# A change to a kernel

A Trainium2 kernel in raw Bass. Each change is traced through the code before it is run; then its result is given, and at the end why.

## The inputs

From the reference program:

~~~python
kernel_name = 'mk_lm_tower_d2_tok_ids512_r4_a0b03f'
~~~

The reference program's inputs, by name, type and shape:

~~~text
x: int32 [4, 512]
itok_BS_0_4999: int32 [4, 512]
fside_BS_numeric_value: float32 [4, 512]
mask_BS_i1_0: int32 [4, 512]
L0_tok_event_table: float32 [5000, 128]
L0_tok_value_table: float32 [1250, 128]
L0_tok_w1: float32 [1, 64]
L0_tok_b1: float32 [64]
L0_tok_w2: float32 [64, 128]
L0_tok_b2: float32 [128]
L0_attn_Wq: float32 [128, 128]
L0_attn_bq: float32 [128]
L0_attn_Wk: float32 [128, 128]
L0_attn_bk: float32 [128]
L0_attn_Wv: float32 [128, 128]
L0_attn_bv: float32 [128]
L0_attn_Wo: float32 [128, 128]
L0_attn_bo: float32 [128]
L0_ffn_Wq: float32 [128, 1024]
L0_ffn_bq: float32 [1024]
L0_ffn_keys: float32 [8, 2, 64, 64]
L0_ffn_w_down: float32 [4096, 128]
L0_ffn_w_up: float32 [4096, 128]
L1_attn_w_q: float32 [128, 512]
L1_attn_w_k: float32 [128, 512]
L1_attn_w_v: float32 [128, 512]
L1_attn_w_out: float32 [512, 128]
L1_attn_b_out: float32 [128]
L1_ffn_gate_weight: float32 [128, 16]
L1_ffn_w1: float32 [16, 128, 128]
L1_ffn_b1: float32 [16, 128]
L1_ffn_w2: float32 [16, 128, 128]
L1_ffn_b2: float32 [16, 128]
~~~

## The kernel

This version passes the check below. Parts that the changes do not touch are left out, as marked.

~~~python
import concourse.bass as bass
from concourse import mybir
from contextlib import ExitStack
def tower(nc, x_idx, val_idx, num_rows, mask_idx, event_table, value_table, tok_w1, tok_b1, tok_w2b2,
          a0_wqkv, a0_bqkv, a0_wo, a0_bo, pk_wqT, pk_bq, pk_keys, pk_down, pk_up,
          a1_wq, a1_wk, a1_wv, a1_wo, a1_bo, moe_gate, moe_w1, moe_b1, moe_w2, moe_b2, out):
    F32, F16, F32R = mybir.dt.float32, mybir.dt.float16, mybir.dt.float32r
    I32, U32, U16 = mybir.dt.int32, mybir.dt.uint32, mybir.dt.uint16
    ALU, ACT, AX = mybir.AluOpType, mybir.ActivationFunctionType, mybir.AxisListType
    ds = bass.ds
    P = 128
    B, S, D = 4, 512, 128
    TPB = S // P
    NT = B * TPB
    EPS = 1e-5
    HD = tok_w1.shape[0]
    H = 8
    UNITS = H * TPB
    DH0 = D // H
    AUG = 32
    HPG = P // AUG
    DH1 = 64
    NK, TOP = 64, 8
    HK = H * TOP
    NU, NV = 128, 32
    HALF = P // 2
    GT = 16
    GP = HALF // GT
    T2 = HALF // 2
    P_UNIT = 1024.0
    NG = NV // 4
    IG = 4
    NE, CAP = 16, S // 16 * 2
    EP = 32
    EMB = (0, 4, 5, 6)
    VD, VP = GP - 1, GP + 1
    LOGITS = (0, 1, 6)
    KEY_BANKS = (1, 2, 3, 0)
    FIRST_QKV = (4, 5, 6, 7)
    DRAIN_QKV = (7, 6, 0, 1)
    EARLY_GATHERS = 13
    KT_EARLY = 4
    GATED = 10
    with ExitStack() as ctx:
        def sb(name, shape, dt=F32):
            return ctx.enter_context(nc.sbuf_tensor(name, shape, dt))
        def sem(name):
            return ctx.enter_context(nc.semaphore(name))
        bank = [ctx.enter_context(nc.psum_tensor(f"bank{i}", [P, 512], F32))[:, :] for i in range(2)]
        quad = ctx.enter_context(nc.psum_tensor("quad", [P, 4, 512], F32))
        bank += [quad[:, i, :] for i in range(4)]
        bank += [ctx.enter_context(nc.psum_tensor(f"bank{i}", [P, 512], F32))[:, :] for i in (6, 7)]
        uvpT16 = bank[7].bitcast(F16)[:, 256:256 + 4 * P].rearrange("p (n t) -> p n t", n=4)
        h = sb("h", [P, NT * D])
        ident = sb("ident", [P, P])
        ones = sb("ones", [P, P])
        table_out = sb("table_out", [1, 2])
        mhalf = sb("mhalf", [P, TPB])
        def h_tile(t):
            return h[:, ds(t * D, D)]
        stats = sb("stats", [P, TPB, 6])
        mv = sb("mv", [P, TPB, 2])
        veps = sb("veps", [P, TPB])
# ... lines 64 to 83 left out
        class Scope:
            def __init__(self):
                self.stack = ExitStack()
            def sb(self, name, shape, dt=F32):
                return self.stack.enter_context(nc.sbuf_tensor(name, shape, dt))
            def close(self):
                self.stack.close()
# ... lines 91 to 101 left out
                    self.rspread = sc.sb(n + "_rspread", [P, TPB, HPG, AUG])
                    self.rT = sc.sb(n + "_rT", [P, S])
                else:
                    self.en = sc.sb(n + "_en", [P, 3, S])
                    self.rowsum = sc.sb(n + "_rowsum", [P, 4])
                    self.rrec = sc.sb(n + "_rrec", [P, 4])
        num_b, tanhT = wd_t[0:HD, 0:B * S], wd_t[0:HD + 1, B * S:2 * B * S]
        ev_rows, vv_rows = wu_t[:, 0:NT * D], wu_t[:, NT * D:2 * NT * D]
        idx_e = sb("idx_e", [P, NT], I32)
        idx_v = sb("idx_v", [P, NT], I32)
        mask_i = sb("mask_i", [P, NT], I32)
        mask_f = sb("mask_f", [P, NT])
        w1c = sb("w1c", [HD, 1])
        b1c = sb("b1c", [HD, 1])
        sB = Scope()
        mB = AttentionMemory("a0", sB, 1, True)
        oT0 = sB.sb("oT0", [P, H // HPG, S])
        qkv0 = sB.sb("qkv0", [P, TPB, 3 * D])
        q_aug = sB.sb("q_aug", [P, TPB * H, AUG])
        k_aug = sB.sb("k_aug", [P, TPB * H, AUG])
        q_st = sB.sb("q_st", [P, TPB * H, 4, AUG])
        k_st = sB.sb("k_st", [P, TPB * H, 2, 2, AUG])
        HALF_UNITS = UNITS // 2
        R_BANK = (7, 2)
        st0 = sB.sb("st0", [P, 12, TPB, H])
        dev, dev2, k2, q2 = [q_st[:, :, n, 0:DH0].rearrange("p (h j) d -> p j h d", j=TPB) for n in range(4)]
        q4 = qkv0[:, :, 0:D].rearrange("p j (h d) -> p j h d", h=H)
        k4 = qkv0[:, :, D:2 * D].rearrange("p j (h d) -> p j h d", h=H)
        key_load = q_st[:].rearrange("p n q a -> p (n q a)")
        wqT_s, keys_s, bqb_s = [key_load[:, n * 1024:(n + 1) * 1024].rearrange("p (h d) -> p h d", h=H) for n in range(3)]
        qa = q_aug[:].rearrange("p (h j) a -> p j h a", j=TPB)
        ka = k_aug[:].rearrange("p (h j) a -> p j h a", j=TPB)
        both = [P, TPB * H // 2, 2, AUG]
        sB.close()
        sC = Scope()
        relu_in_t = sC.sb("relu_in", [P, 2, NV, P])
        vals_t = sC.sb("vals", [P, NV * P])
        vals = vals_t[:].rearrange("p (v t) -> p v t", v=NV)
        one_u = sC.sb("one_u", [P, T2, NU, 2], F16)
        one_v = sC.sb("one_v", [P, T2, NV, 2], F16)
        w_v = sC.sb("w_v", [P, T2, 2, 2, NV, 2], F16)
        g_sb = sC.sb("g_sb", [P, 3, GT * NV])
        sC.sb("attention_tail", [P, 1664])
        iota_u = sC.sb("iota_u", [P, NU, 2], F16)
        iota_v = sC.sb("iota_v", [P, NV, 2], F16)
        middle = sC.sb("middle", [P, 1])
        iota8 = sC.sb("iota8", [P, TOP, HK], F16)
# ... lines 149 to 166 left out
        def half(q):
            return slice(q * UNITS // 2, (q + 1) * UNITS // 2)
        def weigh_args(t, c, k, weights):
            tok = slice(c * GT + k * GT // 2, c * GT + (k + 1) * GT // 2)
            return (vals.rearrange("p v (q t) -> p v q t", q=2)[:, :, :, tok],
                    relu_in_t[:, t % 2].rearrange("p v (q t) -> p v q t", q=2)[:, :, :, tok],
                    weights.rearrange("p (t q v) -> p v q t", q=2, v=NV), ALU.mult)
        def xnT_tile(t):
            return xnT[:, (t % TPB) * P:(t % TPB + 1) * P]
# ... lines 176 to 180 left out
        QP = H // 2
# ... lines 182 to 208 left out
        emb_masked = sem("emb_masked")
        r_spread, rT_ps, rT_sb = sem("sums_spread"), sem("sumsT_in_psum"), sem("sumsT_in_sbuf")
        out_dma = sem("out_dma")
        class LN:
            def __init__(self, n):
                self.var = sem(n + "_var_ready")
                self.rstd = sem(n + "_rstd_ready")
                self.xn = sem(n + "_xn_ready")
                self.ps = sem(n + "_xnT_in_psum")
                self.sb = sem(n + "_xnT_in_sbuf")
        lnB, lnC, lnD, lnE = LN("lnB"), LN("lnC"), LN("lnD"), LN("lnE")
        class ATT:
            def __init__(self, n, mem, oT, group, scale):
# ... lines 222 to 228 left out
                self.tr = sem(n + "_expT_in_psum")
                self.hi = sem(n + "_expT_hi")
                self.lo = sem(n + "_expT_lo")
                self.pv = sem(n + "_pv_done")
                self.ots = sem(n + "_outT_in_sbuf")
                self.proj = sem(n + "_projected")
                self.add = sem(n + "_h_added")
        a0, a1 = ATT("a0", mB, oT0, HPG, 1.0), ATT("a1", mD, oT1, 1, DH1 ** -0.5)
        qkv_ps, qkv_sb = sem("qkv_in_psum"), sem("qkv_in_sbuf")
        squares, dev_rdy, k_aug_rdy = sem("squares"), sem("q_centred"), sem("k_aug_ready")
# ... lines 239 to 297 left out
        def _(pool):
            nc.gpsimd.memset(ident[:], 0.0)
            nc.gpsimd.memset(ones[:], 1.0)
            nc.gpsimd.memset(mhalf[:], -0.5)
            nc.gpsimd.memset(ones_r[:].bitcast(F32), 1.0)
            pool.drain()
            nc.gpsimd.affine_select(out=ident[:], in_=ident[:], compare_op=ALU.not_equal, fill=1.0, base=0,
                                    pattern=[[-1, P]], channel_multiplier=1).then_inc(consts, 1)
            def gather(first, stop):
                for n in range(first, stop):
                    t, (rows, idx, table) = n // 2, ((ev_rows, idx_e, event_table), (vv_rows, idx_v, value_table))[n % 2]
                    nc.gpsimd.indirect_dma_start(
                        out=rows[:, t * D:(t + 1) * D], out_offset=None, in_=table,
                        in_offset=bass.IndirectOffsetOnAxis(ap=idx[:, t:t + 1].bitcast(U32), axis=0)).then_inc(gath[t // TPB], 16)
            pool.wait_ge(ld_idx, 32)
            gather(0, EARLY_GATHERS)
            def rstd_step(ln, i, n):
                pool.wait_ge(ln.var, i + 1)
                nc.gpsimd.tensor_tensor(rstd[:, 0:n], veps[:, 0:n], mhalf[:, 0:n], ALU.pow).then_inc(ln.rstd, 1)
            def spread_sums(b, g):
                pool.wait_ge(a0.rc, 2 * b + g + 1)
                if not (isinstance(b, int) and b == 0 and g == 0):
                    pool.wait_ge(rT_ps, 2 * b + g)
                for_rows = [P, HPG, TPB, AUG]
                nc.gpsimd.tensor_tensor(mB.rspread[:].rearrange("p j a n -> p a j n"),
                                        mB.rrec[:, g * HALF_UNITS:(g + 1) * HALF_UNITS].rearrange("p (a j) -> p a j", j=TPB)
                                        .unsqueeze(3).to_broadcast(for_rows),
                                        ones[:, 0:AUG].unsqueeze(1).unsqueeze(1).to_broadcast(for_rows),
                                        ALU.mult).then_inc(r_spread, 1)
            def normalise(a, b):
                m = a.mem
                for s in range(UNITS):
                    pool.wait_ge(a.rc, b * UNITS + s + 1)
                    if s >= 3:
                        pool.wait_ge(a.tr, b * UNITS + s - 2)
                    nc.gpsimd.tensor_tensor(m.en[:, s % 3, :], m.e[:, s % 3, :],
                                            m.rrec[:, s % 4:s % 4 + 1].to_broadcast([P, S]),
                                            ALU.mult).then_inc(a.nr, 1)
# ... lines 336 to 346 left out
            nc.gpsimd.iota(iota8[:], [[1, TOP], [0, HK]], base=0, channel_multiplier=0,
                           allow_small_or_imprecise_dtypes=True)
            nc.gpsimd.tensor_copy(ident16[:], ident[:])
            nc.gpsimd.memset(middle[:], 0.5 - NV)
            pool.drain()
            nc.gpsimd.tensor_scalar(iota_v[:], iota_u[:, 0:NV], 0.5, None, ALU.add)
            nc.gpsimd.memset(psp[:], 0.0).then_inc(consts, 1)
            def weigh_second(t):
                for n, (c, k, slot) in enumerate(((0, 0, 2), (0, 1, 0), (1, 1, 1), (2, 1, 0), (3, 1, 1))):
                    pool.wait_ge(g_cp, t * VP + n + 1)
                    if n == 0:
                        pool.wait_ge(relu_rdy, (t + 1) * NG)
                        pool.wait_ge(onehot, (t + 1) * GP)
                    nc.gpsimd.tensor_tensor(*weigh_args(t, c, k, g_sb[:, slot, :])).then_inc(vals_pool, 1)
            def split_p(t):
                both = [P, 2, HK]
                pool.wait_ge(z_rdy, t + 1)
                nc.gpsimd.tensor_tensor(p32[:].rearrange("p (h k) -> p h k", h=H), pe_[:],
                                        pz[:, 2].unsqueeze(2).to_broadcast([P, H, TOP]), ALU.mult).then_inc(p_done, 1)
                pool.drain()
                if t:
                    pool.wait_ge(uvpT_ps, t)
                nc.gpsimd.tensor_copy(uvp[:, 2], p32[:].unsqueeze(1).to_broadcast(both))
                pool.drain()
                nc.gpsimd.tensor_tensor(uvp[:, 3], p32[:].unsqueeze(1).to_broadcast(both), uvp[:, 2],
                                        ALU.subtract).then_inc(p_split, 1)
            def normalise_xn(i):
                if i:
                    pool.wait_ge(lnC.ps, i * TPB)
                pool.drain()
                for j in range(TPB):
                    last = nc.gpsimd.tensor_scalar(xn[:, j, :], h_tile(i * TPB + j), mv[:, j, 0:1], rstd[:, j:j + 1],
                                                   ALU.subtract, ALU.mult)
                last.then_inc(lnC.xn, 1)
# ... lines 381 to 397 left out
        def _(act):
            def copy_xnT(ln, i, n=S, src=None, dst=None):
                act.wait_ge(ln.ps, i + 1)
                nc.scalar.copy(xnT[:, 0:n] if dst is None else dst,
                               bank[7][:, 0:n]).then_inc(ln.sb, 1)
            def copy_rT(b, g):
                act.wait_ge(rT_ps, 2 * b + g + 1)
                nc.scalar.copy(mB.rT[:], bank[R_BANK[g]][:, :]).then_inc(rT_sb, 1)
            def attention(a, b, next_ln=None, n=None, dst=None, tail=None, early_ln=None):
                m = a.mem
                def exp(s):
                    act.wait_ge(a.mx, b * UNITS + s + 1)
                    if s >= 3:
                        act.wait_ge(a.tr if a is a0 else a.nr, b * UNITS + s - 2)
                    sum_at = s if a is a0 else s % 4
                    nc.scalar.activation(m.e[:, s % 3, :], bank[LOGITS[s % 3]][:, :], ACT.Exp,
                                         bias=m.negmax[:, s % 4:s % 4 + 1],
                                         accum_out=m.rowsum[:, sum_at:sum_at + 1]).then_inc(a.ex, 1)
                def expT_hi(s):
                    hd, j = s // TPB, s % TPB
                    act.wait_ge(a.tr, b * UNITS + s + 1)
                    if j == 0 and hd >= 2:
                        act.wait_ge(a.pv, b * UNITS + TPB * (hd - 1))
                    nc.scalar.copy(m.eT[:, hd % 2, 0, :, j * P:(j + 1) * P],
                                   bank[2 + s % 2].rearrange("p (c n) -> p c n", c=TPB)).then_inc(a.hi, 1)
                def outT(g):
                    act.wait_ge(a.pv, b * UNITS + TPB * a.group * (g + 1))
                    nc.scalar.copy(a.oT[:, g, :], bank[4 + g % 2]).then_inc(a.ots, 1)
                for s in range(UNITS + 9):
                    if s < UNITS:
                        exp(s)
                    if 0 <= s - 3 < UNITS:
                        expT_hi(s - 3)
                    done = s - 8
                    if a is not a0 and done > 0 and done % (TPB * a.group) == 0:
                        outT(done // (TPB * a.group) - 1)
                    if a is a0 and s == HALF_UNITS + 5:
                        copy_rT(b, 0)
                    if s == UNITS + 4 and next_ln is not None:
                        copy_xnT(next_ln, b + 1 if n is None else n, dst=dst)
                    if s == UNITS - 2 and early_ln is not None:
                        copy_xnT(early_ln, b + 1)
                    if tail is not None:
                        tail(s)
            act.wait_ge(ld_tok, 80)
            for b in range(B):
                nc.scalar.activation(tanhT[0:HD, b * S:(b + 1) * S], num_b[:, b * S:(b + 1) * S], ACT.Tanh,
                                     bias=b1c[:, 0:1], scale=w1c[:, 0:1]).then_inc(tanh_done, 1)
            def copy_kT(b, n):
                act.wait_ge(augT_ps, b * 2 * H + n + 1)
                nc.scalar.copy(mB.kT[:, 0, n, :], bank[n % 4][:, :]).then_inc(augT_act, 1)
            def heads0(b, before=None):
                act.wait_ge(qkv_sb, b * TPB + TPB)
                nc.scalar.square(k2, k4).then_inc(squares, 1)
                nc.scalar.copy(ka[:, :, :, 0:DH0], k4)
                nc.scalar.activation(table_out[:, 0:1], ones[0:1, 0:1], ACT.Sqrt)
                if before is not None:
                    copy_rT(before, 1)
                act.wait_ge(dev_rdy, b + 1)
                nc.scalar.square(dev2, dev).then_inc(squares, 1)
                nc.scalar.square(q2, q4).then_inc(squares, 1)
                act.drain()
                act.wait_ge(k_aug_rdy, b + 1)
                nc.scalar.copy(k_st[:, half(0), :, 0, :].bitcast(F32R), k_aug[:, half(0)].unsqueeze(2).to_broadcast(both)).then_inc(st_hi, 1)
                act.wait_ge(sig2, b + 1)
# ... lines 463 to 482 left out
            act.wait_ge(consts, 1)
            copy_xnT(lnB, 0)
            for n in range(2):
                act.wait_ge(kw_ps, n + 1)
# ... lines 487 to 492 left out
            with act.Fori(0, B - 1) as b:
                attention(a0, b, early_ln=lnB)
                heads0(b + 1, b)
            def copy_xnT_tile(t):
                copy_xnT(lnC, t, P, dst=xnT_tile(t))
            def copy_scores(t):
                if t >= 2:
                    act.wait_ge(idx_rdy, t - 1)
                for q in range(2):
                    act.wait_ge(sc_ps, t * 2 + q + 1)
                    nc.scalar.copy(sc[:, t % 2, 4 * q:4 * q + 4].rearrange("p h a n -> p (h a n)"),
                                   bank[q][:, :]).then_inc(sc_sb, 1)
            def relu_inner(t, first, last):
                if first == 0 and t >= 2:
                    act.wait_ge(vals_rdy, (t - 1) * VD)
                    act.wait_ge(vals_pool, (t - 1) * VP)
                for g in range(first, last):
                    act.wait_ge(in_ps, t * NG + g + 1)
                    nc.scalar.activation(relu_in_t[:, t % 2, IG * g:IG * g + IG, :],
                                         bank[g % 2][:, :].rearrange("p (v t) -> p v t", v=IG),
                                         ACT.Relu, scale=1.0 / P_UNIT).then_inc(relu_rdy, 1)
            def expand_indices(t):
                act.wait_ge(idx_rdy, t + 1)
                if t:
                    act.wait_ge(ij_rdy, t)
                for s in range(2):
                    each = i8[:, :, s, :].rearrange("p h a -> p a h").unsqueeze(3).to_broadcast([P, TOP, H, TOP])
                    if s:
                        last = nc.scalar.activation(i8e[:, s], each, ACT.Identity, bias=middle[:, 0:1])
                    else:
                        nc.scalar.mul(i8e[:, s], each, 2.0)
                last.then_inc(i8e_rdy, 1)
            def softmax_exp(t):
                act.wait_ge(best, t + 1)
                nc.scalar.activation(pe_[:], pe_[:], ACT.Exp).then_inc(pexp, 1)
            def copy_uvpT(t):
                act.wait_ge(uvpT_ps, t + 1)
                if t >= 2:
                    act.wait_ge(onehot, (t - 1) * GP)
                for q in range(2):
                    rows = slice(q * HALF, (q + 1) * HALF)
                    src = uvpT16[rows, :, q * HALF:(q + 1) * HALF]
                    nc.scalar.copy(uv[rows, t % 2], src[:, 0:2])
                    last = nc.scalar.copy(psp[rows, t % 2, :, :, q, :].rearrange("p t k a -> p k t a"),
                                          src[:, 2:4].rearrange("p k (t a) -> p k t a", a=2))
                last.then_inc(uvpT_sb, 1)
            def copy_weights(t, first, last):
                for c in range(first, last):
                    act.wait_ge(g_ps, t * GP + c + 1)
                    if c == 0:
                        nc.scalar.copy(g_sb[:, 2, :], quad[:, 0, :]).then_inc(g_cp, 1)
                    if c >= 2:
                        act.wait_ge(vals_pool, t * VP + c)
                    nc.scalar.copy(g_sb[:, c % 2, :], quad[:, 2 * (c % 2) + 1, :]).then_inc(g_cp, 1)
            def first_scores(s):
                if s == UNITS + 4:
                    copy_xnT_tile(0)
                if s == UNITS + 6:
                    copy_scores(0)
            attention(a0, B - 1, tail=first_scores)
            copy_rT(B - 1, 1)
            copy_xnT_tile(1)
            copy_scores(1)
# ... lines 556 to 582 left out
            def heads1(b):
                for n in range(NP1):
                    act.wait_ge(p1_ps, b * NP1 + n + 1)
                    src = bank[n % 4][:, :]
                    if n < QP:
                        nc.scalar.mul(mD.qT[0:DH1, 2 * n, :], src[0:DH1, :], a1.scale)
                        nc.scalar.mul(mD.qT[DH1:P, 2 * n + 1, :], src[DH1:P, :], a1.scale).then_inc(p1_hi, 1)
                    elif n < QP + H:
                        nc.scalar.copy(mD.kT[:, 0, n - QP, :], src).then_inc(p1_hi, 1)
                    else:
                        nc.scalar.copy(mD.v[:, n - QP - H, :, 0:DH1],
                                       src.rearrange("p (h d) -> p h d", h=H)).then_inc(p1_hi, 1)
            copy_xnT(lnD, 0)
            heads1(0)
            with act.Fori(0, B - 1) as b:
# ... lines 598 to 600 left out
            for b in range(1, B):
                copy_xnT(lnE, b, dst=xnT_all[:, b * S:(b + 1) * S])
            act.wait_ge(lg_exp_in, 1)
            nc.scalar.activation(logit, logit, ACT.Exp).then_inc(lg_exp, 1)
            def gelu(b, e):
                act.wait_ge(hid_ps, b * NE + e + 1)
                if isinstance(b, int) and b == 0 and e < 2:
                    pass
                else:
                    act.wait_ge(y_ps, b * NE + e - 1)
                nc.scalar.activation(hidT[:, e % 2, :], bank[e % 2][:, :], ACT.Gelu_apprx_tanh,
                                     bias=b1e[:, e:e + 1]).then_inc(hid_sb, 1)
            def keep_y0(e):
                act.wait_ge(y_ps, e + 1)
                nc.scalar.copy(y0[:, e, :], bank[2 + e % 2]).then_inc(y0_sb, 1)
# ... lines 616 to 629 left out
        def _(dve):
            V = nc.vector
            def ln_stats(ln, first, n):
                for j in range(n):
                    V.bn_stats(stats[:, j, :], h_tile(first + j))
                dve.drain()
                for j in range(n):
                    V.bn_aggr(mv[:, j, :], stats[:, j, :])
                dve.drain()
                V.tensor_scalar(veps[:, 0:n], mv[:, 0:n, 1], EPS, None, ALU.add).then_inc(ln.var, 1)
            def ln_scale(ln, i, first, n):
                if ln is lnE and i:
                    dve.wait_ge(ln.ps, i)
                dve.wait_ge(ln.rstd, i + 1)
                for j in range(n):
                    last = V.tensor_scalar(xn[:, j, :], h_tile(first + j), mv[:, j, 0:1], rstd[:, j:j + 1],
                                           ALU.subtract, ALU.mult)
                last.then_inc(ln.xn, 1)
            def layer_norm(ln, i, first, n):
                ln_stats(ln, first, n)
                ln_scale(ln, i, first, n)
            def outT0(b, g):
                dve.wait_ge(rT_sb, 2 * b + g + 1)
                dve.wait_ge(a0.pv, b * UNITS + (g + 1) * HALF_UNITS)
                V.tensor_tensor(oT0[:, g, :], bank[4 + g % 2], mB.rT[:], ALU.mult).then_inc(a0.ots, 1)
            def attention(a, b, next_ln=None, n=None, early_ln=None, drained=None):
                m = a.mem
                n = b + 1 if n is None else n
                def rowmax(s):
                    dve.wait_ge(a.qk, b * UNITS + s + 1)
                    V.tensor_reduce(m.negmax[:, s % 4:s % 4 + 1], bank[LOGITS[s % 3]][:, :], AX.X, ALU.max,
                                    negate=True).then_inc(a.mx, 1)
                def invert(s):
                    dve.wait_ge(a.ex, b * UNITS + s + 1)
                    if s >= 4:
                        dve.wait_ge(a.nr, b * UNITS + s - 3)
                    V.reciprocal(m.rrec[:, s % 4:s % 4 + 1], m.rowsum[:, s % 4:s % 4 + 1]).then_inc(a.rc, 1)
                def invert_half(g):
                    dve.wait_ge(a.ex, b * UNITS + (g + 1) * HALF_UNITS)
                    cols = slice(g * HALF_UNITS, (g + 1) * HALF_UNITS)
                    V.reciprocal(m.rrec[:, cols], m.rowsum[:, cols]).then_inc(a.rc, 1)
                def expT_lo(s):
                    hd, j = s // TPB, s % TPB
                    dve.wait_ge(a.hi, b * UNITS + s + 1)
                    part = m.eT[:, hd % 2, :, :, j * P:(j + 1) * P]
                    V.tensor_tensor(part[:, 1], bank[2 + s % 2].rearrange("p (c n) -> p c n", c=TPB),
                                    part[:, 0].bitcast(F32), ALU.subtract).then_inc(a.lo, 1)
                for s in range(UNITS + 4):
                    if s < UNITS:
                        rowmax(s)
                    if a is not a0 and 0 <= s - 1 < UNITS:
                        invert(s - 1)
                    if a is a0 and s in (HALF_UNITS + 1, UNITS + 1):
                        invert_half(s // HALF_UNITS - 1)
                    if a is a0 and s == HALF_UNITS + 9:
                        outT0(b, 0)
                    if drained is not None:
                        drained(s)
                    if 0 <= s - 4 < UNITS:
                        expT_lo(s - 4)
                    if s == UNITS - 8 and early_ln is not None:
                        ln_stats(early_ln, n * TPB, TPB)
                    if s == UNITS - 5 and early_ln is not None:
                        ln_scale(early_ln, n, n * TPB, TPB)
                    if s == UNITS and next_ln is not None:
                        ln_stats(next_ln, n * TPB, TPB)
                    if s == UNITS + 2 and next_ln is not None:
                        ln_scale(next_ln, n, n * TPB, TPB)
            def residual(a, b):
                dve.wait_ge(a.proj, b + 1)
                V.tensor_tensor(h[:, ds(b * S, S)], h[:, ds(b * S, S)], bank[6], ALU.add).then_inc(a.add, 1)
# ... lines 701 to 710 left out
            def embed_numbers(b):
                dve.wait_ge(emb_ps, b + 1)
                V.tensor_tensor(h[:, b * S:(b + 1) * S].rearrange("p (j d) -> p j d", j=TPB),
                                bank[EMB[b]][:, :].rearrange("p (j d) -> p j d", j=TPB),
                                mask_f[:, b * TPB:(b + 1) * TPB].unsqueeze(2).to_broadcast([P, TPB, D]),
                                ALU.mult).then_inc(emb_masked, 1)
            def embed(b):
                span = slice(b * S, (b + 1) * S)
                dve.wait_ge(gath[b], 16 * 2 * TPB)
                V.tensor_tensor(ev_rows[:, span], ev_rows[:, span], vv_rows[:, span], ALU.add)
                dve.drain()
                V.tensor_tensor(h[:, span], h[:, span], ev_rows[:, span], ALU.add).then_inc(h_ready, 1)
                dve.drain()
            def add_bias(b, j, banks):
                dve.wait_ge(qkv_ps, b * TPB + j + 1)
                V.tensor_tensor(qkv0[:, j, :], bank[banks[j]][:, 0:3 * D], bqkv0[:], ALU.add).then_inc(qkv_sb, 1)
            def heads0(b, before=None):
                def wide(s):
                    return st0[:, s].unsqueeze(3).to_broadcast([P, TPB, H, DH0])
# ... lines 730 to 740 left out
                V.tensor_tensor(dev, q4, wide(0), ALU.subtract).then_inc(dev_rdy, 1)
                if before is not None:
                    outT0(before, 1)
                dve.drain()
# ... lines 745 to 751 left out
                def k_low(q):
                    dve.wait_ge(st_hi, 4 * b + q + 1)
                    V.tensor_tensor(k_st[:, half(q), :, 1, :].bitcast(F32R), k_aug[:, half(q)].unsqueeze(2).to_broadcast(both),
                                    k_st[:, half(q), :, 0, :], ALU.subtract).then_inc(st_lo, 1)
# ... lines 756 to 774 left out
                V.engine_nop().then_inc(aug, 1)
                if before is not None:
                    residual(a0, before)
                for q in range(2):
                    dve.wait_ge(st_hi, 4 * b + q + 3)
# ... lines 780 to 782 left out
                for a in range(HPG):
                    lo = a * AUG + DH0
                    last = V.tensor_tensor(mB.v[:, :, a:H:HPG, lo:lo + DH0],
                                           qkv0[:, :, 2 * D:].rearrange("p j (g a d) -> p j g a d", a=HPG, d=DH0)[:, :, :, a, :],
                                           mB.v[:, :, a:H:HPG, lo - DH0:lo].bitcast(F32), ALU.subtract)
                last.then_inc(v0_lo, 1)
                for n in range(1, H, 2):
                    dve.wait_ge(augT_ps, b * 2 * H + H + n + 1)
                    V.tensor_copy(mB.qT[:, n, :], bank[n % 4][:, :]).then_inc(augT_dve, 1)
            def keyb_low():
                for n in range(2):
                    dve.wait_ge(kw_sb, n + 3)
                    cols = slice(n * 512, (n + 1) * 512)
                    V.tensor_tensor(keyb[32:33, cols], bank[KEY_BANKS[2 + n]][0:1, :], keyb[0:1, cols].bitcast(F32),
                                    ALU.subtract).then_inc(kb_lo, 1)
# ... lines 798 to 807 left out
            def biases(b):
                def at(s):
                    if s in (UNITS, UNITS + 1):
                        for j in range(2 * (s - UNITS), 2 * (s - UNITS) + 2):
                            add_bias(b, j, DRAIN_QKV)
                return at
            with dve.Fori(0, B - 1) as b:
                attention(a0, b, early_ln=lnB, drained=biases(b + 1))
                heads0(b + 1, b)
            attention(a0, B - 1, lnC, 0)
            outT0(B - 1, 1)
            def half_max(t):
                dve.wait_ge(sc_sb, 2 * t + 2)
                for n in range(2 * H):
                    last = V.max(m8[:, n // 2, n % 2, :], sc[:, t % 2, n // 2, n % 2, :])
                last.then_inc(m8_rdy, 1)
            def half_index(t, first, stop):
                if first == 0:
                    dve.wait_ge(m8_rdy, t + 1)
                    if t:
                        dve.wait_ge(i8e_rdy, t)
                for n in range(first, stop):
                    last = V.max_index(i8[:, n // 2, n % 2, :], m8[:, n // 2, n % 2, :], sc[:, t % 2, n // 2, n % 2, :])
                if stop == 2 * H:
                    last.then_inc(idx_rdy, 1)
            def pair_scores():
                V.tensor_tensor(pair_s[:], m8[:, :, 0, :].unsqueeze(3).to_broadcast([P, H, TOP, TOP]),
                                m8[:, :, 1, :].unsqueeze(2).to_broadcast([P, H, TOP, TOP]), ALU.add).then_inc(pair_rdy, 1)
            def pair_max(t):
                dve.wait_ge(pair_rdy, t + 1)
                for n in range(H):
                    last = V.max(b8[:, n, :], pair_s[:, n].rearrange("p a b -> p (a b)"))
                last.then_inc(b8_rdy, 1)
            def pair_index(t):
                dve.wait_ge(b8_rdy, t + 1)
                if t:
                    dve.wait_ge(p_done, t)
                V.tensor_tensor(pe_[:], b8[:], b8[:, :, 0:1].to_broadcast([P, H, TOP]),
                                ALU.subtract).then_inc(best, 1)
                for n in range(H):
                    last = V.max_index(bi[:, n, :], b8[:, n, :], pair_s[:, n].rearrange("p a b -> p (a b)"))
                last.then_inc(bi_rdy, 1)
            def positions(t):
                flat = bi[:].rearrange("p h k -> p (h k)")
                dve.wait_ge(bi_rdy, t + 1)
                V.tensor_scalar(bab[:, 1], flat, TOP - 1, None, ALU.bitwise_and)
                V.tensor_scalar(bab[:, 0], flat, 3, None, ALU.logical_shift_right).then_inc(bab_rdy, 1)
                dve.wait_ge(pexp, t + 1)
                V.tensor_reduce(pz[:, 0], pe_[:], AX.X, ALU.add).then_inc(z_sum, 1)
# ... lines 857 to 891 left out
            def token_pairs(row, n, values):
                return row.rearrange("p (t a) -> p t a", a=2).unsqueeze(2).to_broadcast([P, n, values, 2])
            def one_v_half(t, q):
                n = T2 // 2
                span = slice(q * n, (q + 1) * n)
                dve.wait_ge(uvpT_sb, t + 1)
                V.tensor_tensor(one_v[:, span], iota_v[:].unsqueeze(1).to_broadcast([P, n, NV, 2]),
                                token_pairs(uv[:, t % 2, 1, q * HALF // 2:(q + 1) * HALF // 2], n, NV),
                                ALU.is_equal).then_inc(one_v_rdy, 1)
            def one_hots(t):
                dve.wait_ge(one_v_rdy, 2 * t + 2)
                V.tensor_tensor(w_v[:].rearrange("p t k q v a -> p t (k q) v a"),
                                one_v[:].unsqueeze(2).to_broadcast([P, T2, 4, NV, 2]),
                                psp[:, t % 2].rearrange("p t k q a -> p t (k q) a").unsqueeze(3).to_broadcast([P, T2, 4, NV, 2]),
                                ALU.mult)
                n = GT // 2
                for c in range(GP):
                    V.tensor_tensor(one_u[:, c * n:(c + 1) * n], iota_u[:].unsqueeze(1).to_broadcast([P, n, NU, 2]),
                                    token_pairs(uv[:, t % 2, 0, c * GT:(c + 1) * GT], n, NU),
                                    ALU.is_equal).then_inc(onehot, 1)
            def weigh(t, c):
                dve.wait_ge(g_ps, t * GP + c + 1)
                if c == 1:
                    dve.wait_ge(relu_rdy, (t + 1) * NG)
                V.tensor_tensor(*weigh_args(t, c, 0, quad[:, 2 * (c % 2), :])).then_inc(vals_rdy, 1)
            def ffn_residual(t):
                dve.wait_ge(ffn_ps, t + 1)
                V.tensor_tensor(h_tile(t), h_tile(t), bank[6][:, 0:D], ALU.add).then_inc(ffn_add, 1)
            dve.wait_ge(consts, 2)
            for t in range(2):
# ... lines 922 to 926 left out
                if t == 0:
                    residual(a0, B - 1)
                    dve.drain()
                positions(t)
# ... lines 931 to 962 left out
            def heads1(b, before=None):
                for n in range(NP1):
                    if n == QP + H and before is not None:
                        residual(a1, before)
                    dve.wait_ge(p1_hi, b * NP1 + n + 1)
# ... lines 968 to 977 left out
                    else:
                        part = mD.v[:, n - QP - H, :, :]
                        V.tensor_tensor(part[:, :, DH1:P], src.rearrange("p (h d) -> p h d", h=H),
                                        part[:, :, 0:DH1].bitcast(F32), ALU.subtract).then_inc(p1_lo, 1)
            layer_norm(lnD, 0, 0, TPB)
            heads1(0)
# ... lines 984 to 1024 left out
            def add_y0(e):
                for j in range(TPB):
                    last = V.scalar_tensor_tensor(h[:, j * D:(j + 1) * D], y0[:, e, j * D:(j + 1) * D],
                                                  gN[:, j * P + e:j * P + e + 1], h[:, j * D:(j + 1) * D],
                                                  ALU.mult, ALU.add)
                return last
# ... lines 1031 to 1046 left out
                                                   ALU.mult, ALU.add)
                    dve.drain()
                V.engine_nop().then_inc(seq_done, 1)
            for e in range(spare * (B - 1), NE):
                last = add_y0(e)
            last.then_inc(seq_done, 1)
        @block.tensor
        def _(pe):
            mm, tp = nc.tensor.matmul, nc.tensor.transpose
            def transpose_xn(ln, i, n=TPB):
                pe.wait_ge(ln.xn, i + 1)
                for j in range(n):
                    last = tp(bank[7][:, j * P:(j + 1) * P], xn[:, j, :], ident[:])
                last.then_inc(ln.ps, 1)
            def transpose_sums(b, g):
                pe.wait_ge(r_spread, 2 * b + g + 1)
                for j in range(TPB):
                    last = tp(bank[R_BANK[g]][:, j * P:(j + 1) * P], mB.rspread[:, j].rearrange("p a n -> p (a n)"), ident[:])
                last.then_inc(rT_ps, 1)
            def attention(a, b, logits, next_ln=None, n=None, tail=None, early_ln=None, drained=None):
                m = a.mem
                def expT(s):
                    pe.wait_ge(a.ex if a is a0 else a.nr, b * UNITS + s + 1)
                    if s >= 2:
                        pe.wait_ge(a.lo, b * UNITS + s - 1)
                    source = m.e if a is a0 else m.en
                    for c in range(TPB):
                        last = tp(bank[2 + s % 2][:, c * P:(c + 1) * P], source[:, s % 3, c * P:(c + 1) * P], ident[:])
                    last.then_inc(a.tr, 1)
                def pv(s):
                    hd, c = s // TPB, s % TPB
                    g = hd // a.group
                    if c == 0:
                        pe.wait_ge(a.lo, b * UNITS + TPB * (hd + 1))
                    if s % (TPB * a.group) == 0 and g >= 2:
                        pe.wait_ge(a.ots, b * a.groups + g - 1)
                    for part in range(2):
                        last = mm(bank[4 + g % 2], m.v[:, c, hd, :], m.eT[:, hd % 2, part, c, :],
                                  start=(hd % a.group == 0 and c == 0 and part == 0),
                                  stop=(hd % a.group == a.group - 1 and c == TPB - 1 and part == 1))
                    last.then_inc(a.pv, 1)
                for s in range(UNITS + 8):
                    if s < UNITS:
                        if s >= 3:
                            pe.wait_ge(a.ex, b * UNITS + s - 2)
                        logits(s)
                    if drained is not None:
                        drained(s)
                    if 0 <= s - 3 < UNITS:
                        expT(s - 3)
                    if s >= 8:
                        pv(s - 8)
                    if a is a0 and s == HALF_UNITS + 4:
                        transpose_sums(b, 0)
                    if a is a0 and s == UNITS + 4:
                        pe.wait_ge(a.lo, b * UNITS + UNITS - 1)
                        transpose_sums(b, 1)
                    if s == UNITS - 4 and early_ln is not None:
                        if a is a0:
                            pe.wait_ge(rT_sb, 2 * b + 1)
                        transpose_xn(early_ln, b + 1)
                    if s == UNITS + 3 and next_ln is not None:
                        transpose_xn(next_ln, b + 1 if n is None else n)
                    if tail is not None:
                        tail(s)
            def project(a, b, wo, bo, beside=None):
                pe.wait_ge(a.ots, b * a.groups + a.groups)
                for j in range(TPB):
                    dst = bank[6][:, j * D:(j + 1) * D]
                    for g in range(a.groups):
                        mm(dst, a.oT[:, g, j * P:(j + 1) * P], wo(g), start=(g == 0), stop=False)
                    last = mm(dst, ones[0:1, :], bo, start=False, stop=True)
                    if j == TPB - 1:
                        last.then_inc(a.proj, 1)
                    elif beside is not None:
                        beside(j)
            pe.wait_ge(ld_tok, 80)
            pe.wait_ge(tanh_done, B + 1)
            for b in range(B):
                for j in range(TPB):
                    last = mm(bank[EMB[b]][:, j * D:(j + 1) * D], tanhT[:, b * S + j * P:b * S + (j + 1) * P], w2b2[:],
                              start=True, stop=True)
                last.then_inc(emb_ps, 1)
            pe.wait_ge(ld_pk, 48)
            for k, lhs in enumerate((wqT_s, bqb_s)):
                if k:
# ... lines 1133 to 1142 left out
            def logits0(s):
                hd, j = s // TPB, s % TPB
                mm(bank[LOGITS[s % 3]][:, :], mB.qT[:, hd, j * P:(j + 1) * P], mB.kT[:, 0, hd, :],
                   start=True, stop=True).then_inc(a0.qk, 1)
            def project0(b):
                project(a0, b, lambda g: wo0[:, g, :], bo0[:])
            def qkv_product(j, banks):
                mm(bank[banks[j]][:, 0:3 * D], xnT[:, j * P:(j + 1) * P], wqkv0[:], start=True, stop=True).then_inc(qkv_ps, 1)
            def qkv_products(b):
                def at(s):
                    if s == UNITS - 1:
                        pe.wait_ge(lnB.sb, b + 2)
                        qkv_product(0, DRAIN_QKV)
                    if s == UNITS:
                        pe.wait_ge(a0.ex, b * UNITS + UNITS - 2)
                        qkv_product(1, DRAIN_QKV)
                    if s == UNITS + 1:
                        for j in (2, 3):
                            pe.wait_ge(a0.ex, b * UNITS + UNITS + j - 3)
                            qkv_product(j, DRAIN_QKV)
                return at
            def heads0(b, before=None):
                if before is None:
                    pe.wait_ge(lnB.sb, b + 1)
                    pe.wait_ge(emb_masked, B)
                    for j in range(TPB):
                        qkv_product(j, FIRST_QKV)
                if before is not None:
                    pe.wait_ge(qkv_sb, b * TPB + 2)
                    project0(before)
                pe.wait_ge(qkv_sb, b * TPB + TPB)
                if before is not None:
                    pe.wait_ge(rT_sb, 2 * before + 2)
                for n in range(2 * H):
                    if before is None and n == 0:
# ... lines 1178 to 1186 left out
                    for j in range(TPB):
                        row = n % H * TPB + j
                        src = q_st[:, row, :, :].rearrange("p q a -> p (q a)") if n >= H else \
                            k_st[:, row, :, :, :].rearrange("p q r a -> p (q r a)")
                        last = tp(bank[n % 4][:, j * P:(j + 1) * P], src, ident[:])
                    last.then_inc(augT_ps, 1)
                pe.wait_ge(v0_lo, b + 1)
# ... lines 1194 to 1197 left out
            with pe.Fori(0, B - 1) as b:
                attention(a0, b, logits0, early_ln=lnB, drained=qkv_products(b))
                heads0(b + 1, b)
            def transpose_tile(t):
                pe.wait_ge(lnC.xn, t // TPB + 1)
                if t >= 2:
                    pe.wait_ge(uvpT_sb, max(min(t - 1, 2), t - 2))
                tp(bank[7][:, 0:P], xn[:, t % TPB, :], ident[:]).then_inc(lnC.ps, 1)
            def score_products(t, inner_done):
                pe.wait_ge(lnC.sb, t + 1)
                if inner_done:
                    pe.wait_ge(relu_rdy, inner_done * NG)
                elif t:
                    pe.wait_ge(sc_sb, 2 * t)
                for q in range(2):
                    span = slice(q * 512, (q + 1) * 512)
                    mm(bank[q][:, :], xnT_tile(t), keyw[:, span], start=True, stop=False)
                    mm(bank[q][:, :], ones_r[:], keyb[:, span], start=False, stop=True).then_inc(sc_ps, 1)
            def scores(t, inner_done):
                transpose_tile(t)
                score_products(t, inner_done)
            def first_scores(s):
                if s == UNITS + 3:
                    transpose_tile(0)
                if s == UNITS + 5:
                    pe.wait_ge(a0.ex, B * UNITS)
                    score_products(0, 0)
            attention(a0, B - 1, logits0, tail=first_scores)
            project0(B - 1)
            pe.wait_ge(rT_sb, 2 * B)
            pe.wait_ge(consts, 2)
            pe.wait_ge(ld_exp, 32)
            def transpose_uvp(t):
                pe.wait_ge(uv_rdy, t + 1)
                pe.wait_ge(p_split, t + 1)
                if t:
                    pe.wait_ge(uvpT_sb, t)
                for n in range(4):
                    last = tp(uvpT16[:, n], uvp[:, n].rearrange("p q k -> p (q k)"), ident16[:])
                last.then_inc(uvpT_ps, 1)
            def inner(t, newest):
                for g in range(NG):
                    if newest is not None and g < 2:
                        pe.wait_ge(sc_sb, newest * 2 + g + 1)
                    else:
                        pe.wait_ge(relu_rdy, t * NG + g - 1)
                    for q in range(IG):
                        last = mm(bank[g % 2][:, q * P:(q + 1) * P], wd[:, IG * g + q, :], xnT_tile(t),
                                  start=True, stop=True)
                    last.then_inc(in_ps, 1)
# ... lines 1248 to 1266 left out
            def combine(t):
                pe.wait_ge(vals_rdy, (t + 1) * VD)
                pe.wait_ge(vals_pool, (t + 1) * VP)
                if t:
                    pe.wait_ge(ffn_add, t)
                for v in range(NV):
                    last = mm(bank[6][:, 0:D], vals[:, v, :], wu[:, v, :], start=(v == 0), stop=(v == NV - 1))
                last.then_inc(ffn_ps, 1)
# ... lines 1275 to 1290 left out
            def logits1(s):
                hd, j = s // TPB, s % TPB
                for part in range(2):
                    last = mm(bank[LOGITS[s % 3]][:, :], mD.qT[:, hd, j * P:(j + 1) * P], mD.kT[:, part, hd, :],
                              start=(part == 0), stop=(part == 1))
                last.then_inc(a1.qk, 1)
            def project1(b, beside=None):
                pe.wait_ge(ld_wo1, 16)
                project(a1, b, lambda g: wo1[:, g, :], bo1[:], beside)
            def heads1(b, before=None):
                pe.wait_ge(lnD.sb, b + 1)
                for n in range(NP1):
                    if n == QP + H and before is not None:
                        project1(before)
                    if n >= 4:
# ... lines 1306 to 1319 left out
            def transpose_early(j):
                if j in (0, 2):
                    b = 1 + j // 2
                    pe.wait_ge(lnE.sb, b)
                    transpose_xn(lnE, b)
            attention(a1, B - 1, logits1, lnE, 0)
            project1(B - 1, transpose_early)
            def gate(b):
                pe.wait_ge(lnE.sb, b + 1)
                for j in range(TPB):
                    last = mm(bank[6][:, (j * B + b) * NE:(j * B + b + 1) * NE],
                              xnT_all[:, b * S + j * P:b * S + (j + 1) * P], gate_w[:], start=True, stop=True)
                last.then_inc(lg_ps, 1)
# ... lines 1333 to 1340 left out
            def up(b, e):
                if not (isinstance(b, int) and b == 0 and e < 2):
                    pe.wait_ge(hid_sb, b * NE + e - 1)
                mm(bank[e % 2][:, :], w1e[:, e, :], xnT_all[:, ds(b * S, S)], start=True, stop=True).then_inc(hid_ps, 1)
            def down(b, e):
                pe.wait_ge(hid_sb, b * NE + e + 1)
                for j in range(TPB):
                    last = mm(bank[2 + e % 2][:, j * D:(j + 1) * D], hidT[:, e % 2, j * P:(j + 1) * P], w2e[:, e, :],
                              start=True, stop=True)
                last.then_inc(y_ps, 1)
            def b2_term(b):
                if b >= 2:
                    pe.wait_ge(y_add, b - 1)
                for j in range(TPB):
                    last = mm(bank[4 + b % 2][:, j * D:(j + 1) * D], gT[b * EP:(b + 1) * EP, j * P:(j + 1) * P],
                              b2e[b * EP:(b + 1) * EP, :], start=True, stop=True)
                last.then_inc(b2_ps, 1)
            up(0, 0)
            pe.wait_ge(aff_rdy, 1)
            for j in range(TPB):
                last = tp(bank[7][:, j * P:(j + 1) * P], aff[:, j].rearrange("p b e -> p (b e)"), ident[:])
            last.then_inc(affT_ps, 1)
            for e in range(NE):
# ... lines 1364 to 1368 left out
                if e == GATED:
                    pe.wait_ge(gT_rdy, 1)
                    for j in range(TPB):
                        last = tp(bank[6][:, j * P:(j + 1) * P], gT[:, j * P:(j + 1) * P], ident[:])
                    last.then_inc(gN_ps, 1)
                if e > GATED and e - GATED <= B:
# ... lines 1375 to 1383 left out
_OUT = ((4, 512, 128), "float32")
def kernel(**inputs):
# ... lines 1386 to 1389 left out
    P, H, NK = 128, 8, 64
    c = np.ascontiguousarray
    def twice(w):
        return c(np.broadcast_to(w.reshape(P, 8, 1, 64), (P, 8, 2, 64))).reshape(P, 1024)
    def by_distance(w):
        w = w.reshape(64, 2, 32, P)
        return c(np.stack([w[:, 0, ::-1], w[:, 1]], 1)).reshape(P, 32, P)
# ... lines 1397 to 1435 left out
    aps = {k: nc.dram_tensor("in_" + k, a.shape, mybir.dt.from_np(a.dtype), kind="ExternalInput").ap()
           for k, a in arrays.items()}
    out = nc.dram_tensor("out_0", _OUT[0], mybir.dt.float32, kind="ExternalOutput").ap()
# ... lines 1439 to 1442 left out
~~~

## The check

Each version is built for the chip and then run in the instruction-level simulator with its race detector on. The run must end, and the outputs must be finite and agree with the reference within bounds. A version can fail by a data race, a semaphore race, a deadlock, NaN or inf, wrong values, a read of memory that it has not written, or a refusal by the build. The simulator fills memory that was never written with NaN and refuses most reads of bytes that still belong to an earlier tile.

## Change 1, to the kernel above

~~~diff
--- before.py
+++ after.py
@@ -37,7 +37,8 @@
     LOGITS = (0, 1, 6)
     KEY_BANKS = (1, 2, 3, 0)
     FIRST_QKV = (4, 5, 6, 7)
-    DRAIN_QKV = (7, 6, 0, 1)
+    DRAIN_QKV = (4, 6, 0, 1)
+    ET = (2, 3, 7)
     EARLY_GATHERS = 13
     KT_EARLY = 4
     GATED = 10
@@ -122,7 +123,7 @@
         q_st = sB.sb("q_st", [P, TPB * H, 4, AUG])
         k_st = sB.sb("k_st", [P, TPB * H, 2, 2, AUG])
         HALF_UNITS = UNITS // 2
-        R_BANK = (7, 2)
+        R_BANK = (2, 2)
         st0 = sB.sb("st0", [P, 12, TPB, H])
         dev, dev2, k2, q2 = [q_st[:, :, n, 0:DH0].rearrange("p (h j) d -> p j h d", j=TPB) for n in range(4)]
         q4 = qkv0[:, :, 0:D].rearrange("p j (h d) -> p j h d", h=H)
@@ -419,11 +420,15 @@
                     if j == 0 and hd >= 2:
                         act.wait_ge(a.pv, b * UNITS + TPB * (hd - 1))
                     nc.scalar.copy(m.eT[:, hd % 2, 0, :, j * P:(j + 1) * P],
-                                   bank[2 + s % 2].rearrange("p (c n) -> p c n", c=TPB)).then_inc(a.hi, 1)
+                                   bank[ET[s % 3]].rearrange("p (c n) -> p c n", c=TPB)).then_inc(a.hi, 1)
                 def outT(g):
                     act.wait_ge(a.pv, b * UNITS + TPB * a.group * (g + 1))
                     nc.scalar.copy(a.oT[:, g, :], bank[4 + g % 2]).then_inc(a.ots, 1)
                 for s in range(UNITS + 9):
+                    if s == UNITS - 3 and early_ln is not None:
+                        copy_xnT(early_ln, b + 1)
+                    if a is a0 and s == HALF_UNITS + 5:
+                        copy_rT(b, 0)
                     if s < UNITS:
                         exp(s)
                     if 0 <= s - 3 < UNITS:
@@ -431,12 +436,8 @@
                     done = s - 8
                     if a is not a0 and done > 0 and done % (TPB * a.group) == 0:
                         outT(done // (TPB * a.group) - 1)
-                    if a is a0 and s == HALF_UNITS + 5:
-                        copy_rT(b, 0)
                     if s == UNITS + 4 and next_ln is not None:
                         copy_xnT(next_ln, b + 1 if n is None else n, dst=dst)
-                    if s == UNITS - 2 and early_ln is not None:
-                        copy_xnT(early_ln, b + 1)
                     if tail is not None:
                         tail(s)
             act.wait_ge(ld_tok, 80)
@@ -672,7 +673,7 @@
                     hd, j = s // TPB, s % TPB
                     dve.wait_ge(a.hi, b * UNITS + s + 1)
                     part = m.eT[:, hd % 2, :, :, j * P:(j + 1) * P]
-                    V.tensor_tensor(part[:, 1], bank[2 + s % 2].rearrange("p (c n) -> p c n", c=TPB),
+                    V.tensor_tensor(part[:, 1], bank[ET[s % 3]].rearrange("p (c n) -> p c n", c=TPB),
                                     part[:, 0].bitcast(F32), ALU.subtract).then_inc(a.lo, 1)
                 for s in range(UNITS + 4):
                     if s < UNITS:
@@ -1067,11 +1068,15 @@
                 m = a.mem
                 def expT(s):
                     pe.wait_ge(a.ex if a is a0 else a.nr, b * UNITS + s + 1)
-                    if s >= 2:
-                        pe.wait_ge(a.lo, b * UNITS + s - 1)
+                    if s >= 3:
+                        pe.wait_ge(a.lo, b * UNITS + s - 2)
+                    if early_ln is not None and s == UNITS - 6:
+                        pe.wait_ge(early_ln.sb, b + 2)
+                    if a is a0 and s == HALF_UNITS + 2:
+                        pe.wait_ge(rT_sb, 2 * b + 1)
                     source = m.e if a is a0 else m.en
                     for c in range(TPB):
-                        last = tp(bank[2 + s % 2][:, c * P:(c + 1) * P], source[:, s % 3, c * P:(c + 1) * P], ident[:])
+                        last = tp(bank[ET[s % 3]][:, c * P:(c + 1) * P], source[:, s % 3, c * P:(c + 1) * P], ident[:])
                     last.then_inc(a.tr, 1)
                 def pv(s):
                     hd, c = s // TPB, s % TPB
@@ -1097,15 +1102,16 @@
                     if s >= 8:
                         pv(s - 8)
                     if a is a0 and s == HALF_UNITS + 4:
+                        pe.wait_ge(a.lo, b * UNITS + HALF_UNITS)
                         transpose_sums(b, 0)
                     if a is a0 and s == UNITS + 4:
                         pe.wait_ge(a.lo, b * UNITS + UNITS - 1)
                         transpose_sums(b, 1)
                     if s == UNITS - 4 and early_ln is not None:
-                        if a is a0:
-                            pe.wait_ge(rT_sb, 2 * b + 1)
+                        pe.wait_ge(a.lo, b * UNITS + UNITS - 8)
                         transpose_xn(early_ln, b + 1)
                     if s == UNITS + 3 and next_ln is not None:
+                        pe.wait_ge(a.lo, b * UNITS + UNITS - 2)
                         transpose_xn(next_ln, b + 1 if n is None else n)
                     if tail is not None:
                         tail(s)
@@ -1218,6 +1224,7 @@
                 score_products(t, inner_done)
             def first_scores(s):
                 if s == UNITS + 3:
+                    pe.wait_ge(a0.lo, B * UNITS - 2)
                     transpose_tile(0)
                 if s == UNITS + 5:
                     pe.wait_ge(a0.ex, B * UNITS)
~~~

### Trace

1. Hunks in order.
- Constants: `DRAIN_QKV` goes from (7,6,0,1) to (4,6,0,1). New `ET = (2, 3, 7)`.
- `R_BANK` goes from (7,2) to (2,2).
- ACT `expT_hi` reads `bank[ET[s % 3]]`. `copy_xnT(early_ln)` moves from the end of s=30 to the head of s=29. `copy_rT(b,0)` moves to the head of s=21.
- DVE `expT_lo` reads `bank[ET[s % 3]]`.
- PE `expT` writes `ET[s % 3]`. Its `a.lo` wait becomes b*32+s-2 from s=3. New waits are `early_ln.sb` at unit 26 and `rT_sb` at unit 18.
- PE loop: `a.lo` waits are added before `transpose_sums(b,0)` (+16), before the early transpose (+24, where the `rT_sb` wait goes) and before the next_ln transpose (+30).
- `first_scores` waits `a0.lo` at 126.

2. Ring of three banks. UNITS=32. Units 0,1,2 use banks 2,3,7; unit 3 returns to bank 2; unit 16 uses 3, 17 uses 7, 29 uses 7, 30 uses 2 and 31 uses 3. Is a bank rewritten while being read? Unit 3 waits `a.lo` >= b*32+1, so lo(0) is complete. Lo(0) itself waited `a.hi`, so the ACT read is over too. Unit 31 waits +29, which is lo(28), also bank 3. PE, ACT and DVE all index `ET[s % 3]`. The steady ring closes, with no two engines in one bank.

3. Entry to the ring. Units 0..2 have no `lo` wait. Who used bank 7 before unit 2? For b=0 it is `FIRST_QKV` j=3, read by `add_bias`; PE `heads0` waits `qkv_sb` at b*TPB+TPB before the q/k transposes. The earlier lnB transpose in bank 7 is covered by `lnB.sb`. For b>=1 it is unit 29 of the previous pass, and pv(28) waited lo for all 32 units. For a1, `heads1` waits `lnD.sb` b+1 before attention. Banks 2 and 3 at units 0 and 1 keep their old first use, after `rT_sb` 2*before+2. Lines in `heads0` are partly left out; nothing printed there names bank 7.

4. Row-sum transpose in bank 2. At PE s=20, expT(17) (bank 7) has just been issued. Bank 2 last held unit 15, and the new wait +16 means lo(15) is done. The next bank 2 user is unit 18 at s=21, which waits `rT_sb` 2b+1. Values: b=0 gives 1; after both halves of b=0 the count is 2; b=1 waits 3. Only ACT `copy_rT` raises it. The overwrite is closed by `if a is a0 and s == HALF_UNITS + 2`.

5. Can that wait form a cycle? ACT exp(21) waits `a.tr` >= b*32+19, which is expT(18), and that waits for `copy_rT(b,0)`. At its old place after exp(21), ACT would block itself. The copy now stands before exp(21). It needs `rT_ps` from PE s=20, which needs ex up to unit 17, lo(15) and `r_spread`. Lo(15) is at DVE s=19 and needs hi(15), ACT s=18. `r_spread` comes from `invert_half(0)` at DVE s=17, needing ex 16. DVE s=19 needs qk 20, PE s=19. All lie earlier than ACT s=21. No cycle. DVE `outT0(b,0)` at s=25 needs pv(15) from PE s=23; that PE step needs ex 21 units and lo(17), both reached.

6. Early lnB transpose. At PE s=28, expT(25) used bank 3, and bank 7 last held unit 23. The wait +24 gives lo(23), DVE s=27. `lnB.xn` b+2 comes from `ln_scale` in the same DVE trip; its rstd comes from Pool after `ln_stats` at s=24. Bank 7 is next written by unit 26 at PE s=29, which waits `early_ln.sb` b+2. Count: `copy_xnT(lnB, 0)` gives 1, trip b=0 gives 2, and the wait is 2; b=2 waits 4 and gets it. The value matches.

7. Cycle around that wait? ACT s=29 copies before exp(29). Exp(29) waits `a.tr` +27, which is unit 26, waiting for that copy. The copy precedes it, needing only PE s=28. That step needs ex 26, lo(23) and xn, all from ACT up to s=26 and DVE s=27. No cycle. `xnT` is overwritten only after `lnB.ps`, behind which the previous qkv products lie on in-order PE.

8. Bank 4 for qkv product 0. This is the new destination. At PE s=31, `qkv_product(0)` writes bank 4 after `lnB.sb`. Bank 4 holds group 0 (units 0..15), drained by DVE `outT0(b,0)` at s=25. Is that read ordered? PE has no `ots` wait here. It has waited `a.lo` +24 at s=28, and lo(23) is issued on DVE at s=27, after `outT0`. The Trainium skill page on PSUM calls the VectorE queue strict FIFO, and the VectorE page says the next op does not start until the pipe empties unless it is not held. The FIFO queue finishes lo(23), whose increment PE waits for, after `outT0(b,0)`; several DVE instructions and semaphore waits also stand between s=25 and lo(23): rowmax(26), lo(22), rowmax(27) and `ln_scale`, with PSUM and SBUF reads. In addition, rowmax(26) and later incs are themselves waited for. So the read is past.

9. Does anything else hold bank 4 then? PV at s=31 is unit 23, g=1, bank 5. Units 24..31 are also bank 5, and `outT0(b,1)` reads bank 5. The start flag on bank 4 clears only bank 4's bits, and group 0 is finished. `add_bias(b+1, 0)` reads bank 4 at DVE s=32, with the shared tuple. The next write, pv(0) of b+1, follows PE's wait on all `qkv_sb`. Product 1 in bank 6 waits ex +30, unit 29; products 2 and 3 wait +31 and +32 for banks 0 and 1. Unchanged and right. Leaving bank 7 in the tuple would have met unit 29 at s=32 reading or writing it; bank 4 avoids that.

10. Tail of the pass. At PE s=36, wait +31 means lo(30), the last bank 2 unit; `transpose_sums(b,1)` then writes bank 2. Unit 31 is in bank 3. `heads0` rewrites bank 2 only after `rT_sb` 2*before+2. `mB.rT` is rewritten by `copy_rT(b,1)` after lo(30), later than `outT0(b,0)`. `copy_rT(b+1,0)` follows +16 of the next pass, later than `outT0(b,1)`.

11. Last a0 pass, b=3. There is no early_ln. `first_scores` at s=35 waits `a0.lo` 126 = 96+30, so lo(29), the last bank 7 unit, is done (DVE s=33). LnC xn follows at DVE s=34. ACT copies at s=36. Scores use banks 0 and 1 after ex 128. Closed, no cycle.

12. a1 path. `exp` waits `a.nr`, and Pool waits `a.tr`, so deeper banks do not change `e` or `en` reuse. With next_ln, PE s=35 waits +30, lo(29), then writes bank 7; for lnE, `transpose_early` waits `lnE.sb`. The ACT call sites for the a1 loop are left out. If they pass early_ln, steps 6 and 7 would have to be traced again for a1, where PE s=28 needs nr 26 from invert(25) at DVE s=26. Does the removed `rT_sb` wait at s=28 matter? Bank 7 no longer carries the sums, and unit 18 has already waited it.

13. Weighing. Every new bank reuse has a completion wait with the right count, and the two moved ACT copies stand before the exps that would otherwise lock. The riskiest new access is `qkv_product(0)` into bank 4, closed by `pe.wait_ge(a.lo, b * UNITS + UNITS - 8)` behind `outT0(b, 0)` on DVE. The residual risk lies in lines left out. The forecast is a pass.

Verdict before the run: it passes the check (chance of passing: 89 in 100).

### Result

The version passed the check. It also gave the right result on a Trainium2 chip.

## Why change 1 passed

A near version deadlocked:

~~~text
DeadlockException: Deadlock detected!
simulate(): machine quiescent with 22 timeline(s) still parked — deadlock:
  core 0 I-1064: parked on SemWait { wait: SyncWait { sync_type: semaphore, id: 146, ant_name: Some("a0_expT_in_psum"), wait_mode: sem_ge_reg, wait_value: None, wait_reg: Some("Activation_tmp_1038") }, receive_overhead_ns: 8 }
  core 0 I-209: parked on SemWait { wait: SyncWait { sync_type: semaphore, id: 121, ant_name: Some("lnB_var_ready"), wait_mode: sem_ge_reg, wait_value: None, wait_reg: Some("Pool_tmp_206") }, receive_overhead_ns: 35 }
[cut]
~~~

From that version to this one:

~~~diff
--- before.py
+++ after.py
@@ -426,10 +426,10 @@
                     nc.scalar.copy(a.oT[:, g, :], bank[4 + g % 2]).then_inc(a.ots, 1)
                 for s in range(UNITS + 9):
-                    if s < UNITS:
-                        exp(s)
                     if s == UNITS - 3 and early_ln is not None:
                         copy_xnT(early_ln, b + 1)
                     if a is a0 and s == HALF_UNITS + 5:
                         copy_rT(b, 0)
+                    if s < UNITS:
+                        exp(s)
                     if 0 <= s - 3 < UNITS:
                         expT_hi(s - 3)
~~~

The place most easily broken is the ACT queue at s=21 and s=29. PE `expT` now holds unit 18 on `pe.wait_ge(rT_sb, 2 * b + 1)` and unit 26 on `pe.wait_ge(early_ln.sb, b + 2)`, because banks 2 and 7 are borrowed for the sums and xnT transposes. `exp(21)` waits `a.tr` at b*32+19, which is unit 18; `exp(29)` waits b*32+27, which is unit 26. This version puts `copy_rT(b, 0)` and `copy_xnT(early_ln, b + 1)` ahead of `exp(s)`, so each release is issued before the wait that needs it. The rule, from the code: an in-order queue must not wait on something that its own later instruction releases.

The near version issues `exp(s)` first. ACT then waits for unit 18, PE for `rT_sb`, and the copy stands behind the wait. Its message has ACT parked on `a0_expT_in_psum`. Pool is parked on `lnB_var_ready`, which DVE raises from `ln_stats` at s=24, so the stop is likely at s=21 of a loop pass; the second cycle, at s=29, is not reached there.

The earlier kernel also ran `exp` first, safely: inside the pass its PE waited for `rT_sb` only at s=28, after ACT's copy at s=21, and for `lnB.sb` only at s=31, in `qkv_products`. The copy that raises `lnB.sb` stood after `exp(30)`, whose `a.tr` wait is only for unit 27, issued at PE s=30.

The trace in hindsight. Steps 5 and 7 decided it: each finds that the moved copy must stand before `exp(21)` and `exp(29)`, which is the fault of the near version. Step 13 ranks the bank 4 write as riskiest; that access is sound as well.

Step 8 is false in part: it lists "`ln_scale`" among the instructions that "stand between s=25 and lo(23)". At DVE s=27 the loop calls `expT_lo(23)` first and `ln_scale` after it. What stands between is lo(21), rowmax(26), lo(22) and rowmax(27); the closure holds, since lo(23), whose increment PE waits for, still comes after `outT0(b,0)` on DVE.

Steps 3 and 12 rested partly on left-out lines of `heads0` and the a1 loop. The passing run settles those doubts for the simulator, and the chip run gave the right result.

To carry over. When a borrowed PSUM bank adds a PE wait on a copy's semaphore, check that the copying engine issues the copy before any of its own waits that depend on that PE step, at each borrowed unit.
